# Unpacking the two edge counts of each PSUM cell: from scaled rounding on the Scalar engine to an integer copy with mask and shift on the Vector engine

A Trainium2 kernel in raw Bass, reviewed for correctness before it was run.

## The reference

~~~python
import numpy as np
import jax
import jax.numpy as jnp
def _softmax(x, axis=-1):
    return jax.nn.softmax(x, axis=axis)
def _gelu(x):
    return jax.nn.gelu(x, approximate=True)
def _silu(x):
    return jax.nn.silu(x)
def _sigmoid(x):
    return jax.nn.sigmoid(x)
def _layernorm(x, axis=-1, eps=1e-05):
    m = jnp.mean(x, axis=axis, keepdims=True)
    v = jnp.var(x, axis=axis, keepdims=True)
    return (x - m) / jnp.sqrt(v + eps)
def _scatter_add(tgt, idx, src, axis=0):
    return tgt.at[idx].add(src)
def _segment_sum(src, seg, n):
    return jax.ops.segment_sum(src, seg, n)
kernel_name = 'mk_gnn_ffn_d1_gnn_r32_2cafde'
def setup_inputs(seed: int=0):
    np.random.seed(seed)
    _w = jnp.asarray
    def _rec_inputs():
        import jax
        import jax.numpy as jnp
        _gk = jax.random.key(seed)
        x = -6.415e-05 + 1 * jax.random.normal(jax.random.fold_in(_gk, 1), (625, 512), jnp.float32)
        src = jax.random.randint(jax.random.fold_in(_gk, 2), (10000,), 0, 625, jnp.int32)
        dst = jnp.minimum((625 * jax.random.uniform(jax.random.fold_in(_gk, 3), (10000,)) ** 2.0).astype(jnp.int32), 19999)
        _o = jnp.argsort(dst, stable=True)
        src = src[_o]
        dst = dst[_o]
        return (x, src, dst)
    x, src, dst = _rec_inputs()
    def _L0_gnn_setup():
        import jax, jax.numpy as jnp
        import numpy as np
        N = 625
        E_RAND = 4375
        D_IN = 512
        D_OUT = 512
        SLOPE = 0.2
        key = jax.random.key(seed)
        k1, k2, k3, k4 = jax.random.split(key, 4)
        nodes = jax.random.normal(k1, (N, D_IN), dtype=jnp.float32)
        ei = jax.random.randint(k2, (2, E_RAND), 0, N, dtype=jnp.int64)
        loops = jnp.arange(N, dtype=jnp.int64)
        edge_index = jnp.concatenate([ei, jnp.stack([loops, loops])], axis=1)
        W = jax.random.normal(k3, (D_IN, D_OUT), dtype=jnp.float32) * (1.0 / np.sqrt(D_IN))
        b_w = jnp.zeros((D_OUT,), dtype=jnp.float32)
        a = jax.random.normal(k4, (2 * D_OUT,), dtype=jnp.float32) * (1.0 / np.sqrt(2 * D_OUT))
        b_a = jnp.zeros((), dtype=jnp.float32)
        return {'nodes': nodes, 'edge_index': edge_index, 'W': W, 'b_w': b_w, 'a': a, 'b_a': b_a}
    _L0_gnn_all = _L0_gnn_setup()
    _L0_gnn_in = {k: v for k, v in _L0_gnn_all.items() if k in ('W', 'b_w', 'a', 'b_a')}
    del _L0_gnn_all
    def _L0_ffn_setup():
        import jax, jax.numpy as jnp
        import numpy as np
        DIM, DEPTH, MULT = (512, 3, 4)
        E = 2 ** DEPTH
        HID = MULT * DIM
        B, S = (4, 1024)
        def _leaf_probs(flat_x, rw, rb):
            n_tok = flat_x.shape[0]
            leaf = jnp.ones((n_tok, 1), dtype=flat_x.dtype)
            for d in range(DEPTH):
                off, n = (2 ** d - 1, 2 ** d)
                logits = flat_x @ rw[off:off + n].T + rb[off:off + n]
                p = jax.nn.sigmoid(logits)
                leaf = (leaf[:, :, None] * jnp.stack([1.0 - p, p], axis=2)).reshape(n_tok, 2 * n)
            return leaf
        key = jax.random.key(seed)
        ks = jax.random.split(key, 7)
        sd = 1.0 / np.sqrt(DIM)
        sh = 1.0 / np.sqrt(HID)
        return {'x': jax.random.normal(ks[0], (B, S, DIM), dtype=jnp.float32), 'rw': jax.random.normal(ks[1], (E - 1, DIM), dtype=jnp.float32) * sd, 'rb': jax.random.normal(ks[2], (E - 1,), dtype=jnp.float32) * sd, 'w1': jax.random.normal(ks[3], (E, DIM, HID), dtype=jnp.float32) * sd, 'b1': jax.random.normal(ks[4], (E, HID), dtype=jnp.float32) * sd, 'w2': jax.random.normal(ks[5], (E, HID, DIM), dtype=jnp.float32) * sh, 'b2': jax.random.normal(ks[6], (E, DIM), dtype=jnp.float32) * sh}
    _L0_ffn_all = _L0_ffn_setup()
    _L0_ffn_in = {k: v for k, v in _L0_ffn_all.items() if k in ('rw', 'rb', 'w1', 'b1', 'w2', 'b2')}
    del _L0_ffn_all
    return {'x': x, 'src': src, 'dst': dst, 'L0_gnn_W': _L0_gnn_in['W'], 'L0_gnn_b_w': _L0_gnn_in['b_w'], 'L0_gnn_a': _L0_gnn_in['a'], 'L0_gnn_b_a': _L0_gnn_in['b_a'], 'L0_ffn_rw': _L0_ffn_in['rw'], 'L0_ffn_rb': _L0_ffn_in['rb'], 'L0_ffn_w1': _L0_ffn_in['w1'], 'L0_ffn_b1': _L0_ffn_in['b1'], 'L0_ffn_w2': _L0_ffn_in['w2'], 'L0_ffn_b2': _L0_ffn_in['b2']}
def reference(x, src, dst, L0_gnn_W, L0_gnn_b_w, L0_gnn_a, L0_gnn_b_a, L0_ffn_rw, L0_ffn_rb, L0_ffn_w1, L0_ffn_b1, L0_ffn_w2, L0_ffn_b2):
    import jax
    import jax.numpy as jnp
    def _L0_gnn_ref(nodes, edge_index, W, b_w, a, b_a):
        import jax, jax.numpy as jnp
        import numpy as np
        N = 625
        E_RAND = 4375
        D_IN = 512
        D_OUT = 512
        SLOPE = 0.2
        h = nodes @ W + b_w
        src = edge_index[0]
        dst = edge_index[1]
        s_dst = h @ a[:D_OUT]
        s_src = h @ a[D_OUT:]
        e = jax.nn.leaky_relu(s_dst[dst] + s_src[src] + b_a, negative_slope=SLOPE)
        w = jnp.exp(e)
        denom = jax.ops.segment_sum(w, dst, num_segments=N)
        alpha = w / denom[dst]
        out = jax.ops.segment_sum(alpha[:, None] * h[src], dst, num_segments=N)
        return out
    def _L0_ffn_ref(x, rw, rb, w1, b1, w2, b2):
        import jax, jax.numpy as jnp
        import numpy as np
        DIM, DEPTH, MULT = (512, 3, 4)
        E = 2 ** DEPTH
        HID = MULT * DIM
        B, S = (4, 1024)
        def _leaf_probs(flat_x, rw, rb):
            n_tok = flat_x.shape[0]
            leaf = jnp.ones((n_tok, 1), dtype=flat_x.dtype)
            for d in range(DEPTH):
                off, n = (2 ** d - 1, 2 ** d)
                logits = flat_x @ rw[off:off + n].T + rb[off:off + n]
                p = jax.nn.sigmoid(logits)
                leaf = (leaf[:, :, None] * jnp.stack([1.0 - p, p], axis=2)).reshape(n_tok, 2 * n)
            return leaf
        b, s, dim = x.shape
        flat_x = x.reshape(b * s, dim)
        leaf_probs = _leaf_probs(flat_x, rw, rb)
        h = jnp.einsum('nd,edh->neh', flat_x, w1) + b1[None]
        h = jax.nn.gelu(h, approximate=False)
        y = jnp.einsum('neh,ehd->ned', h, w2) + b2[None]
        out = jnp.einsum('ned,ne->nd', y, leaf_probs)
        return out.reshape(b, s, dim)
    edge_index = jnp.stack([src, dst])
    x = x + _L0_gnn_ref(_layernorm(x, axis=-1), edge_index, L0_gnn_W, L0_gnn_b_w, L0_gnn_a, L0_gnn_b_a)
    x = x + _L0_ffn_ref(_layernorm(x, axis=-1)[None], L0_ffn_rw, L0_ffn_rb, L0_ffn_w1, L0_ffn_b1, L0_ffn_w2, L0_ffn_b2)[0]
    return x
_drawn_inputs = setup_inputs
def setup_inputs(seed=0):
    import zlib
    import numpy as np
    out = dict(_drawn_inputs(seed))
    spreads = {'L0_gnn_b_w': (0.0, 0.1)}
    factors = {'L0_ffn_rb': 8.0, 'L0_ffn_b1': 4.556, 'L0_ffn_b2': 6.472}
    for name, (base, spread) in spreads.items():
        noise = np.random.default_rng([zlib.crc32(name.encode()), seed]).standard_normal(out[name].shape)
        drawn = base * np.exp(spread * noise) if base else spread * noise
        out[name] = jnp.asarray(drawn.astype(out[name].dtype))
    for name, factor in factors.items():
        out[name] = (out[name] * factor).astype(out[name].dtype)
    return out
~~~

## The kernel before

This version passed the check below.

Parts that the change does not touch are left out, as marked.

~~~python
from contextlib import ExitStack
import concourse.bass as bass
from concourse import mybir
ALU = mybir.AluOpType
ACT = mybir.ActivationFunctionType
F32 = mybir.dt.float32
F32R = mybir.dt.float32r
F16 = mybir.dt.float16
I32 = mybir.dt.int32
P = 128
N = 625
TB = 125
NB = N // TB
D = 512
DK = D // P
E = 8
HID = 2048
HT = HID // P
CW = 512
CH = HID // CW
TC = CW // P
NP = N + 1
HALVES = ((0, 314), (314, 312))
ROUND_DOWN = 0.4375
UNITS = 2 * HT
PIECES = DK + TC
EPS = 1e-5
SLOPE = 0.2
FLT_MAX = 3.4028234663852886e38
EDGES = 10000
EC = EDGES // TB
LO_N = 313
OW = 314
SW = 626
FIELD = 4096.0
FIELD_BITS = 12
STEP = 4
OH_STEPS = 3
GROUPS = (7, 7, 6)
ACT_ROWS = (1, 1, 2, 2, 2, 1, 1, 0, 0) + (1,) * 10 + (0,)
WARM_UP = 9
CONSTS = 8
assert sum(GROUPS) * STEP == EC and max(GROUPS) * STEP * TB < FIELD
def gnn_ffn_kernel(nc, x, src, dst, w_gnn, b_w, a_vec, b_a, rw_t, rb, w1, b1_t, w2, b2, out):
    with ExitStack() as ctx:
        def sb(scope, name, shape, dt=F32):
            return scope.enter_context(nc.sbuf_tensor(name, shape, dt))
        def sem(name):
            return ctx.enter_context(nc.semaphore(name))
        y_ps = ctx.enter_context(nc.psum_tensor("y_ps", [P, NB, 512], F32))
        r_ps = ctx.enter_context(nc.psum_tensor("r_ps", [P, 3, 512], F32))
# ... lines 52 to 73 left out
        with ExitStack() as gnn:
            wg_raw = w_raw[0][:, 0:DK, :]
            count = sb(gnn, "count", [TB, NB, 2, OW], I32)
            hg_hi = sb(gnn, "hg_hi", [TB, NB, D], F32R)
            hg_lo = sb(gnn, "hg_lo", [TB, NB, D], F32R)
# ... lines 79 to 92 left out
            scratch = ex_sl[:, 0, 0:D]
            diag = ex_sl[:, 1, 0:N].rearrange("p (b n) -> p b n", b=NB)
            ones_f = sb(gnn, "ones_f", [TB, TB])
            iota_src = sb(gnn, "iota_src", [TB, SW], F16)
            edge_i = sb(gnn, "edge_i", [TB, 2, EC], I32)
            edge_f = sb(gnn, "edge_f", [TB, 2, EC])
            upper = sb(gnn, "upper", [TB, EC])
            dst_lo = sb(gnn, "dst_lo", [TB, EC])
            dst_val = sb(gnn, "dst_val", [TB, EC])
            dst_lo_neg = sb(gnn, "dst_lo_neg", [TB, EC])
            dst_val_neg = sb(gnn, "dst_val_neg", [TB, EC])
            distance = sb(gnn, "distance", [TB, 2, OW], F16)
            neg_mean = sb(gnn, "neg_mean", [TB, NB])
            shift = sb(gnn, "shift", [TB, NB])
            count_up = sb(gnn, "count_up", [TB, NB, OW], I32)
            count_dn = sb(gnn, "count_dn", [TB, NB, OW], I32)
            den = sb(gnn, "den", [TB, NB])
            den_safe = sb(gnn, "den_safe", [TB, NB])
            rden = sb(gnn, "rden", [TB, NB])
            with ExitStack() as early:
                wg_hi = sb(early, "wg_hi", [P, DK, D], F32R)
                wg_lo = sb(early, "wg_lo", [P, DK, D], F32R)
                oh_src = sb(early, "oh_src", [TB, OH_STEPS * STEP, SW], F16)
                oh_dst = sb(early, "oh_dst", [TB, OH_STEPS * STEP, OW], F16)
            with ExitStack() as late:
                attn_hi = sb(late, "attn_hi", [TB, NB, NP], F32R)
                attn_lo = sb(late, "attn_lo", [TB, NB, NP], F32R)
        w_raw.append(sb(ctx, "w_raw1", [P, PIECES, CW]))
        w_hi.append(sb(ctx, "w_hi1", [P, PIECES, CW], F32R))
# ... lines 122 to 137 left out
        dve_seq = sem("dve_seq")
        ve_ready = sem("ve_ready")
        rstd_ready = sem("rstd_ready")
        xn_ready = sem("xn_ready")
        tp_done = sem("tp_done")
        xt_hi_ready = sem("xt_hi_ready")
        xt_ready = sem("xt_ready")
        wg_hi_ready = sem("wg_hi_ready")
        wg_ready = sem("wg_ready")
        hg_done = sem("hg_done")
        oh_ready = sem("oh_ready")
        oh_far_ready = sem("oh_far_ready")
        distance_ready = sem("distance_ready")
        oh_used = sem("oh_used")
        count_up_ready = sem("count_up_ready")
        up_added = sem("up_added")
        dn_added = sem("dn_added")
        keys_ready = sem("keys_ready")
        counts_read = sem("counts_read")
        shift_ready = sem("shift_ready")
        hg_ready = sem("hg_ready")
        hg_hi_ready = sem("hg_hi_ready")
        hg_lo_ready = sem("hg_lo_ready")
        rb_ready = sem("rb_ready")
        tree_done = sem("tree_done")
        tree_read = sem("tree_read")
        cnt_done = sem("cnt_done")
        scores_ready = sem("scores_ready")
        diag_ready = sem("diag_ready")
        sbc_done = sem("sbc_done")
        sbc_copied = sem("sbc_copied")
        ex_max = sem("ex_max")
        ex_ready = sem("ex_ready")
# ... lines 171 to 235 left out
        def _(pool):
# ... lines 237 to 242 left out
            pool.memset(minus_half[:], -0.5).then_inc(consts_ready, 1)
            pool.memset(ones_f[:], 1.0).then_inc(consts_ready, 1)
            pool.memset(xt_hi[:, :, N:NP].bitcast(F32), 0.0).then_inc(consts_ready, 1)
            pool.memset(xt_lo[:, :, N:NP].bitcast(F32), 0.0).then_inc(consts_ready, 1)
            pool.memset(rwt[:], 0.0).then_inc(consts_ready, 1)
            pool.memset(e_neg_t[:, N:NP], 0.0).then_inc(consts_ready, 1)
            pool.memset(s_bc[:, N:NP], 0.0).then_inc(consts_ready, 1)
            pool.wait_ge(consts_ready, CONSTS)
            pool.wait_ge(ve_ready, 1)
            pool.tensor_tensor(rstd[:], var_eps[:], minus_half[:], ALU.pow).then_inc(rstd_ready, 1)
            for k in range(DK):
                pool.wait_ge(wg_hi_ready, k + 1)
                pool.tensor_tensor(wg_lo[:, k, :], wg_raw[:, k, :], wg_hi[:, k, :].bitcast(F32),
                                   ALU.subtract).then_inc(wg_ready, 1)
            for jb in range(NB):
                pool.wait_ge(count_up_ready, jb + 1)
                pool.tensor_copy(count[:, jb, 1, :], count_up[:, jb, :]).then_inc(up_added, 1)
            def weight_lo(*pieces):
                for m in pieces:
                    pool.wait_ge(w_hi_ready, m + 1)
                    pool.tensor_tensor(w_lo[0][:, m, :], w_raw[0][:, m, :], w_hi[0][:, m, :].bitcast(F32),
                                       ALU.subtract).then_inc(w_ready, 1)
            for b in range(NB):
                pool.wait_ge(hg_hi_ready, b + 1)
                pool.tensor_tensor(hg_lo[:, b, :], h[:, b % 2, :], hg_hi[:, b, :].bitcast(F32),
                                   ALU.subtract).then_inc(hg_lo_ready, 1)
                if b >= 1:
                    weight_lo(2 * b - 2, 2 * b - 1)
            pool.wait_ge(rt_hi_ready, 1)
            pool.tensor_tensor(rwt_lo[:], rwt[:], rwt_hi[:].bitcast(F32), ALU.subtract).then_inc(rt_ready, 1)
            for gr in (1, 2):
                for jb in range(NB):
                    pool.wait_ge(up_added, NB * (gr - 1) + jb + 1)
                    pool.wait_ge(count_up_ready, NB * gr + jb + 1)
                    pool.tensor_tensor(count[:, jb, 1, :], count[:, jb, 1, :], count_up[:, jb, :],
                                       ALU.add).then_inc(up_added, 1)
                    pool.wait_ge(counts_read, NB * gr + jb + 1)
                    if gr == 2:
                        pool.wait_ge(dn_added, jb + 1)
                    pool.tensor_tensor(count[:, jb, 0, :], count[:, jb, 0, :], count_dn[:, jb, :],
                                       ALU.add).then_inc(dn_added, 1)
            for b in range(NB):
                pool.wait_ge(ve_ready, 2 + b)
                pool.tensor_tensor(rstd[:, b:b + 1], var_eps[:, b:b + 1], minus_half[:, b:b + 1],
                                   ALU.pow).then_inc(rstd_ready, 1)
                if b < NB - 1:
                    pool.wait_ge(rstd_ready, 2 + b)
                    pool.tensor_tensor(shift[:, b:b + 1], neg_mean[:, b:b + 1], rstd[:, b:b + 1],
                                       ALU.mult).then_inc(shift_ready, 1)
        @block.scalar
        def _(act):
            def normalize(b):
                act.activation(xn[:, b, :], acc[:, b, :], ACT.Identity, bias=shift[:, b:b + 1],
                               scale=rstd[:, b:b + 1]).then_inc(xn_ready, 1)
            def transposed_hi(*blocks):
                for i in blocks:
                    b = i % NB
                    act.wait_ge(tp_done, i + 1)
                    act.activation(xt_hi[:, :, b * TB:(b + 1) * TB],
                                   r_ps[:, TP_BANK[i], 0:DK * TB].rearrange("p (k n) -> p k n", k=DK),
                                   ACT.Copy).then_inc(xt_hi_ready, 1)
            def far(*steps):
                for i in steps:
                    if i >= OH_STEPS:
                        act.wait_ge(oh_used, i - (OH_STEPS - 1))
                    for r in range(ACT_ROWS[i]):
                        n = sum(ACT_ROWS[:i]) + r
                        c = STEP - ACT_ROWS[i] + r
                        col = slice(STEP * i + c, STEP * i + c + 1)
                        if n >= 2:
                            act.wait_ge(oh_far_ready, n - 1)
                        act.activation(distance[:, n % 2, :], iota_src[:, 0:OW], ACT.Abs,
                                       bias=dst_lo_neg[:, col]).then_inc(distance_ready, 1)
                        act.wait_ge(distance_ready, n + 1)
                        act.activation(oh_dst[:, i % OH_STEPS * STEP + c, :], distance[:, n % 2, :], ACT.Relu,
                                       bias=dst_val[:, col], scale=dst_val_neg[:, col]).then_inc(oh_far_ready, 1)
            def upper_count(gr, jb):
                if jb < NB - 1:
                    act.wait_ge(cnt_done, (NB - 1) * gr + jb + 1)
                else:
                    act.wait_ge(oh_used, sum(GROUPS[:gr + 1]))
                if gr >= 1 and jb == 0:
                    act.wait_ge(counts_read, NB * gr)
                    act.wait_ge(up_added, NB * gr)
                act.activation(count_up[:, jb, :], y_ps[0:TB, jb, 0:OW], ACT.Copy, scale=1.0 / FIELD,
                               bias=-ROUND_DOWN).then_inc(count_up_ready, 1)
            def upper_counts(gr):
                for jb in range(NB):
                    upper_count(gr, jb)
            def attention_hi(jb):
                act.wait_ge(attn_ready, jb + 1)
                act.activation(attn_hi[:, jb, :], ex_lin[:, jb, :], ACT.Copy).then_inc(attn_hi_ready, 1)
            def weight_hi(*pieces):
                for m in pieces:
                    act.activation(w_hi[0][:, m, :], w_raw[0][:, m, :], ACT.Copy).then_inc(w_hi_ready, 1)
            def h_hi_part(b):
                act.wait_ge(hg_ready, b + 1)
                act.activation(hg_hi[:, b, :], h[:, b % 2, :], ACT.Copy).then_inc(hg_hi_ready, 1)
            def exponentials(jb):
                act.activation(ex_lin[:, jb, :], s_bc[:], ACT.Exp, bias=s_src_b[:, jb:jb + 1]).then_inc(ex_ready, 1)
                if jb >= 2:
                    act.wait_ge(ex_max, jb - 1)
                act.activation(ex_sl[:, jb % 2, :], s_bc[:], ACT.Exp, bias=s_src_s[:, jb:jb + 1],
                               scale=SLOPE).then_inc(ex_ready, 1)
            act.wait_ge(iota_ready, 1)
            act.wait_ge(keys_ready, 1)
            far(0, 1, 2, 3, 4, 5, 6)
            act.wait_ge(wg_in, 16)
            for k in range(DK):
                act.activation(wg_hi[:, k, :], wg_raw[:, k, :], ACT.Copy).then_inc(wg_hi_ready, 1)
            act.wait_ge(shift_ready, 1)
            for b in range(NB):
                normalize(b)
            transposed_hi(0, 1, 2)
            upper_counts(0)
            transposed_hi(3, 4)
            far(9, 10)
            act.wait_ge(w_in[0], 32)
            for b in range(NB):
                h_hi_part(b)
                if b >= 1:
                    weight_hi(2 * b - 2, 2 * b - 1)
                if b < NB - 1:
                    far(11 + b)
            act.wait_ge(ffn_vec_in, 48)
            act.activation(rwt_hi[:], rwt[:], ACT.Copy).then_inc(rt_hi_ready, 1)
            act.wait_ge(sbc_done, 1)
            act.wait_ge(consts_ready, CONSTS)
            act.activation(s_bc[:, 0:4 * TB], r_ps[0:TB, 1, 0:4 * TB], ACT.Copy).then_inc(sbc_copied, 1)
            act.activation(s_bc[:, 4 * TB:N], r_ps[0:TB, 2, 0:TB], ACT.Copy).then_inc(sbc_copied, 1)
            far(15)
            upper_counts(1)
            far(16)
            act.wait_ge(sbc_copied, 2)
            act.wait_ge(scores_ready, 1)
            exponentials(0)
            far(17)
            exponentials(1)
            far(18)
            for jb in range(2, NB):
                exponentials(jb)
            for jb in range(NB - 1):
                upper_count(2, jb)
            attention_hi(0)
            upper_count(2, NB - 1)
            for jb in range(1, NB):
                attention_hi(jb)
            for b in range(NB - 1):
                act.wait_ge(shift_ready, 2 + b)
                normalize(b)
                if 1 <= b <= 2:
                    transposed_hi(NB + b - 1)
                if b == 2:
                    transposed_hi(NB + 2)
            transposed_hi(NB + 3, NB + 4)
            act.wait_ge(rb_ready, 1)
            for hf, (n0, nw) in enumerate(HALVES):
                act.wait_ge(router_done, hf + 1)
                w = min(nw, N - n0)
                act.activation(e_neg_t[:, n0:n0 + w], y_ps[0:7, hf, 0:w], ACT.Exp, bias=rb_neg[:],
                               scale=-1.0).then_inc(e_neg_ready, 1)
            def expert(e, last):
                act.wait_ge(b1_ready, e + 1)
                for c in range(CH):
                    for t in range(TC):
                        j = TC * c + t
                        for hf, (n0, nw) in enumerate(HALVES):
# ... lines 410 to 413 left out
                            act.activation(g[:, j % 2, n0:n0 + nw], r_ps[:, u % 3, 0:nw], ACT.Gelu,
                                           bias=b1_now[:, j:j + 1]).then_inc(gelu_done, 1)
                        if last and c == CH - 1:
                            continue
                        for m in (2 * t, 2 * t + 1):
                            s = (c + 1) % 2
                            if m == 0:
                                act.wait_ge(w_in[s], e * (32 * CH // 2) + 32 * ((c + 1) // 2 + 1))
                            if c == CH - 1 and m == PIECES - 1:
                                act.wait_ge(gelu_done, e * UNITS + UNITS)
                            act.activation(w_hi[s][:, m, :], w_raw[s][:, m, :], ACT.Copy).then_inc(w_hi_ready, 1)
                if not last:
                    act.activation(b1_now[:], b1_sb[:, bass.ds(e * HT + HT, HT)], ACT.Copy).then_inc(b1_ready, 1)
            act.activation(b1_now[:], b1_sb[:, 0:HT], ACT.Copy).then_inc(b1_ready, 1)
            with act.Fori(0, E - 1) as e:
                expert(e, False)
            expert(E - 1, True)
        @block.vector
        def _(dve):
# ... lines 433 to 446 left out
                                  xt_hi[:, :, b * TB:(b + 1) * TB].bitcast(F32), ALU.subtract).then_inc(xt_ready, 1)
            def one_hot_step(i):
                if i >= OH_STEPS:
                    dve.wait_ge(oh_used, i - (OH_STEPS - 1))
                for c in range(STEP):
                    s = i % OH_STEPS * STEP + c
                    col = slice(i * STEP + c, i * STEP + c + 1)
                    one_hot = dve.tensor_scalar(oh_src[:, s, :], iota_src[:], edge_f[:, 0, col], None, ALU.is_equal)
                    if c >= STEP - ACT_ROWS[i]:
                        one_hot.then_inc(oh_ready, 1)
                        continue
                    dve.tensor_scalar(oh_dst[:, s, :], iota_src[:, 0:OW], dst_lo[:, col], dst_val[:, col],
                                      ALU.is_equal, ALU.mult).then_inc(oh_ready, 1)
            def lower_count(gr, jb):
                dve.wait_ge(count_up_ready, NB * gr + jb + 1)
                low = count[:, jb, 0, :] if gr == 0 else count_dn[:, jb, :]
                dve.scalar_tensor_tensor(low, count_up[:, jb, :], -FIELD, y_ps[0:TB, jb, 0:OW],
                                         ALU.mult, ALU.add).then_inc(counts_read, 1)
            def scores(b):
                dve.wait_ge(hg_done, b + 1)
                if b >= 2:
                    dve.wait_ge(hg_lo_ready, b - 1)
                dve.tensor_tensor(h[:, b % 2, :], r_ps[0:TB, (b + 2) % 3, :], bw_bc, ALU.add).then_inc(hg_ready, 1)
                dve.wait_ge(hg_ready, b + 1)
                for s, half in ((s_dst, 0), (s_src, 1)):
                    dve.tensor_tensor_reduce(out=scratch, in0=h[:, b % 2, :], in1=a_bc[:, half, :], scale=1.0,
                                             scalar=0.0, op0=ALU.mult, op1=ALU.add,
                                             accum_out=s[:, b:b + 1]).then_inc(dve_seq, 1)
                    dve.wait_ge(dve_seq, landed())
            def exp_max(jb):
                dve.wait_ge(ex_ready, 2 * jb + 2)
                dve.tensor_tensor(ex_lin[:, jb, :], ex_lin[:, jb, :], ex_sl[:, jb % 2, :], ALU.max).then_inc(ex_max, 1)
            dve.wait_ge(edges_in, 32)
            dve.tensor_copy(edge_f[:], edge_i[:]).then_inc(dve_seq, 1)
            dve.wait_ge(dve_seq, landed())
            dve.tensor_scalar(upper[:], edge_f[:, 1, :], float(LO_N), None, ALU.is_ge).then_inc(dve_seq, 1)
            dve.wait_ge(dve_seq, landed())
            dve.scalar_tensor_tensor(dst_lo[:], upper[:], -float(LO_N), edge_f[:, 1, :], ALU.mult,
                                     ALU.add).then_inc(dve_seq, 1)
            landed()
            dve.tensor_scalar(dst_val[:], upper[:], FIELD - 1.0, 1.0, ALU.mult, ALU.add).then_inc(dve_seq, 1)
            landed()
            dve.wait_ge(dve_seq, seq[0])
            dve.tensor_scalar(dst_lo_neg[:], dst_lo[:], -1.0, None, ALU.mult)
            dve.tensor_scalar(dst_val_neg[:], dst_val[:], -1.0, None, ALU.mult).then_inc(keys_ready, 1)
            dve.wait_ge(iota_ready, 1)
            one_hot_step(0)
# ... lines 494 to 500 left out
            dve.wait_ge(dve_seq, seq[0])
            for b in range(NB):
                dve.bn_aggr(moments[:, b, :], stats[:, b, :]).then_inc(dve_seq, 1)
                landed()
            dve.wait_ge(dve_seq, seq[0])
            dve.tensor_scalar(var_eps[:], moments[:, :, 1], EPS, None, ALU.add).then_inc(ve_ready, 1)
            one_hot_step(5)
            dve.wait_ge(rstd_ready, 1)
            dve.scalar_tensor_tensor(shift[:], moments[:, :, 0], -1.0, rstd[:], ALU.mult, ALU.mult).then_inc(shift_ready, 1)
            one_hot_step(6)
            one_hot_step(7)
            one_hot_step(8)
            for b in range(3):
                transposed_lo(b)
            for jb in range(NB):
                lower_count(0, jb)
            transposed_lo(3)
            transposed_lo(4)
            dve.wait_ge(vec_in, 64)
            one_hot_step(9)
            for b in range(NB):
                scores(b)
                if b < NB - 1:
                    one_hot_step(10 + b)
            for b in range(NB):
                dve.tensor_scalar(diag[:, b, :], ident[0:TB, 0:TB], s_dst[:, b:b + 1], None,
                                  ALU.mult).then_inc(diag_ready, 1)
            dve.tensor_scalar(s_src_b[:], s_src[:], ba_bc[:, 0:1], None, ALU.add).then_inc(dve_seq, 1)
            dve.wait_ge(dve_seq, landed())
            dve.tensor_scalar(s_src_s[:], s_src_b[:], SLOPE, None, ALU.mult).then_inc(scores_ready, 1)
            one_hot_step(14)
            one_hot_step(15)
            for jb in range(NB):
                lower_count(1, jb)
            one_hot_step(16)
            one_hot_step(17)
            exp_max(0)
            one_hot_step(18)
            exp_max(1)
            one_hot_step(19)
            for jb in range(2, NB):
                exp_max(jb)
            def weights(jb):
                dve.wait_ge(up_added, 2 * NB + jb + 1)
                dve.wait_ge(dn_added, NB + jb + 1)
                w = ex_lin[:, jb, :].rearrange("p (f n) -> p f n", f=2)
                dve.scalar_tensor_tensor(w, w, FLT_MAX, count[:, jb, :, 0:LO_N], ALU.min, ALU.mult).then_inc(attn_ready, 1)
            def weights_lo(jb):
                dve.wait_ge(attn_hi_ready, jb + 1)
                dve.tensor_tensor(attn_lo[:, jb, :], ex_lin[:, jb, :], attn_hi[:, jb, :].bitcast(F32),
                                  ALU.subtract).then_inc(attn_lo_ready, 1)
            dve.wait_ge(dn_added, NB)
            lower_count(2, 0)
            for jb in range(NB):
                if jb + 1 < NB:
                    lower_count(2, jb + 1)
                if jb == 1:
                    dve.wait_ge(oh_used, sum(GROUPS))
                if jb >= 1:
                    weights_lo(jb - 1)
                weights(jb)
            weights_lo(NB - 1)
            dve.wait_ge(ffn_vec_in, 48)
            dve.tensor_scalar(rb_neg[:], rb_col[:], -1.0, None, ALU.mult).then_inc(rb_ready, 1)
            def second_layernorm(b):
                dve.wait_ge(agg_done, b + 1)
                dve.scalar_tensor_tensor(acc[:, b, :], y_ps[0:TB, b, :], rden[:, b:b + 1], acc[:, b, :],
                                         ALU.mult, ALU.add).then_inc(y_added, 1)
                dve.wait_ge(y_added, b + 1)
                layernorm_stats(b)
                if b < NB - 1:
                    dve.tensor_scalar(neg_mean[:, b:b + 1], moments[:, b, 0:1], -1.0, None, ALU.mult)
                dve.tensor_scalar(var_eps[:, b:b + 1], moments[:, b, 1:2], EPS, None, ALU.add).then_inc(ve_ready, 1)
            def denominators(first, last):
                blocks = slice(first, last)
                dve.wait_ge(den_read, last)
                dve.scalar_tensor_tensor(den_safe[:, blocks], den[:, blocks], 0.0, den[:, blocks],
                                         ALU.is_equal, ALU.add).then_inc(dve_seq, 1)
                dve.wait_ge(dve_seq, landed())
                dve.reciprocal(rden[:, blocks], den_safe[:, blocks]).then_inc(dve_seq, 1)
# ... lines 581 to 587 left out
            dve.wait_ge(den_done, NB)
            for ib in (3, 4):
                dve.tensor_copy(den[:, ib:ib + 1], r_ps[0:TB, 0, 2 * ib:2 * ib + 1]).then_inc(den_read, 1)
            denominators(3, NB)
            second_layernorm(3)
# ... lines 593 to 597 left out
            dve.tensor_scalar(xn[:, NB - 1, :], acc[:, NB - 1, :], moments[:, NB - 1, 0:1], rstd[:, NB - 1:NB],
                              ALU.subtract, ALU.mult).then_inc(xn_ready, 1)
            transposed_lo(NB + 4)
            def leaf_probabilities():
                dve.wait_ge(tree_done, 1)
                dve.tensor_scalar(one_plus[:], y_ps[0:TB, 2, 0:8 * NB].rearrange("p (b n) -> p b n", b=NB)[:, :, 0:7], 1.0,
                                  None, ALU.add).then_inc(tree_read, 1)
                dve.wait_ge(tree_read, 1)
                dve.reciprocal(prob[:, :, :, 1], one_plus[:]).then_inc(dve_seq, 1)
                dve.wait_ge(dve_seq, landed())
                dve.tensor_scalar(prob[:, :, :, 0], prob[:, :, :, 1], -1.0, 1.0, ALU.mult, ALU.add).then_inc(dve_seq, 1)
                dve.wait_ge(dve_seq, landed())
                for m in range(4):
                    dve.tensor_tensor(pair[:, :, m], prob[:, :, 0, m // 2], prob[:, :, 1 + m // 2, m % 2],
                                      ALU.mult).then_inc(dve_seq, 1)
                    landed()
                dve.wait_ge(dve_seq, seq[0])
                for n in range(E):
                    dve.tensor_tensor(leaf[:, :, n], pair[:, :, n // 2], prob[:, :, 3 + n // 2, n % 2],
                                      ALU.mult).then_inc(dve_seq, 1)
                    landed()
                dve.wait_ge(dve_seq, seq[0])
            def expert(e, first, last):
                for c in range(CH):
                    for t in range(TC):
                        j = TC * c + t
                        for hf, (n0, nw) in enumerate(HALVES):
                            u = 2 * j + hf
                            cols = slice(n0, n0 + nw)
                            dve.wait_ge(gelu_done, e * UNITS + u + 1)
                            if hf == 0 and j >= 2:
                                dve.wait_ge(l2_done, e * (HT - 1) + j - 1)
                            dve.tensor_copy(h_hi[:, j % 2, cols], g[:, j % 2, cols]).then_inc(h_hi_ready, 1)
                            dve.wait_ge(h_hi_ready, e * UNITS + u + 1)
                            dve.tensor_tensor(h_lo[:, j % 2, cols], g[:, j % 2, cols],
                                              h_hi[:, j % 2, cols].bitcast(F32), ALU.subtract).then_inc(h_ready, 1)
                        if first and j == 0:
                            leaf_probabilities()
                        if 2 <= j < 2 + NB:
# ... lines 637 to 640 left out
                            dve.scalar_tensor_tensor(acc[:, b, :], b2_bc[:, bass.ds(e, 1), :].rearrange("p e d -> p (e d)"),
                                                     leaf[:, b, bass.ds(e, 1)], acc[:, b, :],
                                                     ALU.mult, ALU.add).then_inc(b2_added, 1)
                        if last and c == CH - 1:
                            continue
                        for m in (2 * t, 2 * t + 1):
# ... lines 647 to 651 left out
                for b in range(NB):
                    dve.wait_ge(y_done, e * NB + b + 1)
                    dve.scalar_tensor_tensor(acc[:, b, :], y_ps[0:TB, b, :], leaf[:, b, bass.ds(e, 1)], acc[:, b, :],
                                             ALU.mult, ALU.add).then_inc(y_added, 1)
            expert(0, True, False)
            with dve.Fori(1, E - 1) as e:
# ... lines 658 to 660 left out
        def _(pe):
# ... lines 662 to 672 left out
            def count_chunk(i, c, jb, start=False, stop=False):
                s = i % OH_STEPS * STEP + c
                return pe.matmul(y_ps[0:TB, jb, 0:OW], oh_src[:, s, jb * TB:(jb + 1) * TB], oh_dst[:, s, :],
                                 start=start, stop=stop)
            def count_first_step():
                for c in range(STEP):
                    pe.wait_ge(oh_ready, c + 1)
                    if c == STEP - ACT_ROWS[0]:
                        pe.wait_ge(oh_far_ready, ACT_ROWS[0])
                    for jb in range(NB):
                        m = count_chunk(0, c, jb, start=c == 0)
                m.then_inc(oh_used, 1)
            def count_steps(*steps, gr, first=False, last=False):
                i = steps[-1]
                pe.wait_ge(oh_ready, (i + 1) * STEP)
                pe.wait_ge(oh_far_ready, sum(ACT_ROWS[:i + 1]))
                for jb in range(NB):
                    if gr >= 1 and first:
                        pe.wait_ge(counts_read, NB * (gr - 1) + jb + 1)
                    for i in steps:
                        for c in range(STEP):
                            m = count_chunk(i, c, jb, start=first and c == 0, stop=last and i == steps[-1] and c == STEP - 1)
                    if last and jb < NB - 1:
                        m.then_inc(cnt_done, 1)
                m.then_inc(oh_used, len(steps))
            def hidden_graph(b):
                if b == 0:
                    pe.wait_ge(wg_ready, DK)
                if b < 3:
                    pe.wait_ge(xt_ready, b + 3)
                else:
                    pe.wait_ge(hg_ready, b - 2)
                for k in range(DK):
# ... lines 706 to 714 left out
            for i in range(1, 6):
                count_steps(i, gr=0)
            for b in range(3):
                transpose_block(b)
            count_steps(6, gr=0, last=True)
            for b in (3, 4):
                pe.wait_ge(xt_ready, b - 2)
                transpose_block(b)
            for b in range(NB):
                hidden_graph(b)
                count_steps(7 + b, gr=1, first=b == 0)
            count_steps(12, gr=1)
            pe.wait_ge(hg_ready, NB - 1)
            for b in range(NB):
# ... lines 729 to 731 left out
            m.then_inc(sbc_done, 1)
            count_steps(13, gr=1, last=True)
            count_steps(14, gr=2, first=True)
            for i in range(15, 18):
                count_steps(i, gr=2)
            count_steps(18, 19, gr=2, last=True)
            def attend(ib, jb, parts):
                cols = slice(ib * TB, (ib + 1) * TB)
                if 0 in parts:
                    pe.matmul(y_ps[0:TB, ib, :], attn_hi[:, jb, cols], hg_hi[:, jb, :], start=jb == 0, stop=False)
                    m = pe.matmul(y_ps[0:TB, ib, :], attn_hi[:, jb, cols], hg_lo[:, jb, :], start=False, stop=False)
                if 1 in parts:
                    m = pe.matmul(y_ps[0:TB, ib, :], attn_lo[:, jb, cols], hg_hi[:, jb, :], start=False,
                                  stop=jb == NB - 1)
                return m
            def denominator(ib, jb, out_ap):
                return pe.matmul(out_ap, ex_lin[:, jb, ib * TB:(ib + 1) * TB], ones_f[:, 0:2],
                                 start=jb == 0, stop=jb == NB - 1)
            pe.wait_ge(hg_lo_ready, NB)
            pe.wait_ge(sbc_copied, 2)
            for jb in range(NB):
                pe.wait_ge(attn_ready, jb + 1)
                for ib in range(3):
                    m = denominator(ib, jb, r_ps[0:TB, ib, 0:2])
                    if jb == NB - 1:
                        m.then_inc(den_done, 1)
                pe.wait_ge(attn_hi_ready, jb + 1)
                for ib in range(3):
                    pe.wait_ge(counts_read, 2 * NB + ib + 1)
                    attend(ib, jb, (0,))
                pe.wait_ge(attn_lo_ready, jb + 1)
                for ib in range(3):
                    m = attend(ib, jb, (1,))
                    if jb == NB - 1:
                        m.then_inc(agg_done, 1)
            pe.wait_ge(den_read, 3)
            for ib in (3, 4):
                for jb in range(NB):
                    m = denominator(ib, jb, r_ps[0:TB, 0, 2 * ib:2 * ib + 2])
                m.then_inc(den_done, 1)
            pe.wait_ge(counts_read, 3 * NB)
            for jb in range(NB):
                m = attend(3, jb, (0, 1))
            m.then_inc(agg_done, 1)
            transpose_block(NB)
            transpose_block(NB + 1)
            for jb in range(NB):
                if jb == 3:
                    pe.wait_ge(den_read, NB)
                    transpose_block(NB + 2)
                m = attend(4, jb, (0, 1))
            m.then_inc(agg_done, 1)
            def router(hf):
                n0, nw = HALVES[hf]
                pe.wait_ge(y_added, hf + 1)
                for k in range(DK):
                    cols = slice(n0, n0 + nw)
                    m = product(y_ps[:, hf, 0:nw], (rwt_hi[:, k, :], rwt_lo[:, k, :]),
                                (xt_hi[:, k, cols], xt_lo[:, k, cols]), k == 0, k == DK - 1)
                m.then_inc(router_done, 1)
            pe.wait_ge(xt_ready, NB + 1)
            transpose_block(NB + 3)
            def tree():
                pe.wait_ge(y_added, 3)
                pe.wait_ge(e_neg_ready, 2)
                for b in range(NB):
                    m = pe.transpose(y_ps[0:TB, 2, 8 * b:8 * b + 7], e_neg_t[:, b * TB:(b + 1) * TB], ident[0:7, 0:7])
                m.then_inc(tree_done, 1)
            def hidden(e, j, halves=(0, 1)):
# ... lines 801 to 814 left out
            def output(e, j):
# ... lines 816 to 821 left out
                for b in range(NB):
                    cols = slice(b * TB, (b + 1) * TB)
                    m = product(y_ps[0:TB, b, :], (h_hi[:, j % 2, cols], h_lo[:, j % 2, cols]),
                                (w_hi[s][:, DK + t, :], w_lo[s][:, DK + t, :]), j == 0, j == HT - 1)
                    if j == HT - 1:
# ... lines 827 to 850 left out
TP_BANK = (0, 1, 2, 0, 1, 1, 2, 0, 1, 2)
def kernel(x, src, dst, L0_gnn_W, L0_gnn_b_w, L0_gnn_a, L0_gnn_b_a, L0_ffn_rw, L0_ffn_rb, L0_ffn_w1, L0_ffn_b1,
# ... lines 853 to 866 left out
    for name, value in ins.items():
        value = np.ascontiguousarray(value)
        arrays[f"in_{name}"] = value
        args[name] = nc.dram_tensor(f"in_{name}", value.shape, mybir.dt.from_np(value.dtype), kind="ExternalInput").ap()
    args["out"] = nc.dram_tensor("out_x", (N, D), F32, kind="ExternalOutput").ap()
# ... lines 872 to 875 left out
~~~

## The change

Each PSUM cell of the edge histogram holds two counts, the lower one in units of 1 and the upper one in units of 4096. The Scalar engine now copies the packed sum once into an int32 SBUF buffer, and that copy alone frees the PSUM bank. The Vector engine then takes the lower count with a bitwise AND and the upper count with a logical right shift. Group 0 goes straight into `count`, so the Pool copy disappears and Pool only adds groups 1 and 2, with `packed_ready`, `dn_ready`, `up_ready`, `up_added` and `dn_added` ordering the stages.

~~~diff
--- before.py
+++ after.py
@@ -20,9 +20,8 @@
 CH = HID // CW
 TC = CW // P
 NP = N + 1
 HALVES = ((0, 314), (314, 312))
-ROUND_DOWN = 0.4375
 UNITS = 2 * HT
 PIECES = DK + TC
 EPS = 1e-5
 SLOPE = 0.2
@@ -103,9 +102,9 @@
             dst_val_neg = sb(gnn, "dst_val_neg", [TB, EC])
             distance = sb(gnn, "distance", [TB, 2, OW], F16)
             neg_mean = sb(gnn, "neg_mean", [TB, NB])
             shift = sb(gnn, "shift", [TB, NB])
-            count_up = sb(gnn, "count_up", [TB, NB, OW], I32)
+            packed = sb(gnn, "packed", [TB, NB, OW], I32)
             count_dn = sb(gnn, "count_dn", [TB, NB, OW], I32)
             den = sb(gnn, "den", [TB, NB])
             den_safe = sb(gnn, "den_safe", [TB, NB])
             rden = sb(gnn, "rden", [TB, NB])
@@ -148,13 +147,14 @@
         oh_ready = sem("oh_ready")
         oh_far_ready = sem("oh_far_ready")
         distance_ready = sem("distance_ready")
         oh_used = sem("oh_used")
-        count_up_ready = sem("count_up_ready")
+        up_ready = sem("up_ready")
+        dn_ready = sem("dn_ready")
         up_added = sem("up_added")
         dn_added = sem("dn_added")
         keys_ready = sem("keys_ready")
-        counts_read = sem("counts_read")
+        packed_ready = sem("packed_ready")
         shift_ready = sem("shift_ready")
         hg_ready = sem("hg_ready")
         hg_hi_ready = sem("hg_hi_ready")
         hg_lo_ready = sem("hg_lo_ready")
@@ -253,11 +253,8 @@
             for k in range(DK):
                 pool.wait_ge(wg_hi_ready, k + 1)
                 pool.tensor_tensor(wg_lo[:, k, :], wg_raw[:, k, :], wg_hi[:, k, :].bitcast(F32),
                                    ALU.subtract).then_inc(wg_ready, 1)
-            for jb in range(NB):
-                pool.wait_ge(count_up_ready, jb + 1)
-                pool.tensor_copy(count[:, jb, 1, :], count_up[:, jb, :]).then_inc(up_added, 1)
             def weight_lo(*pieces):
                 for m in pieces:
                     pool.wait_ge(w_hi_ready, m + 1)
                     pool.tensor_tensor(w_lo[0][:, m, :], w_raw[0][:, m, :], w_hi[0][:, m, :].bitcast(F32),
@@ -271,15 +268,15 @@
             pool.wait_ge(rt_hi_ready, 1)
             pool.tensor_tensor(rwt_lo[:], rwt[:], rwt_hi[:].bitcast(F32), ALU.subtract).then_inc(rt_ready, 1)
             for gr in (1, 2):
                 for jb in range(NB):
-                    pool.wait_ge(up_added, NB * (gr - 1) + jb + 1)
-                    pool.wait_ge(count_up_ready, NB * gr + jb + 1)
-                    pool.tensor_tensor(count[:, jb, 1, :], count[:, jb, 1, :], count_up[:, jb, :],
+                    pool.wait_ge(up_ready, NB * gr + jb + 1)
+                    if gr == 2:
+                        pool.wait_ge(up_added, jb + 1)
+                        pool.wait_ge(dn_added, jb + 1)
+                    pool.tensor_tensor(count[:, jb, 1, :], count[:, jb, 1, :], packed[:, jb, :],
                                        ALU.add).then_inc(up_added, 1)
-                    pool.wait_ge(counts_read, NB * gr + jb + 1)
-                    if gr == 2:
-                        pool.wait_ge(dn_added, jb + 1)
+                    pool.wait_ge(dn_ready, NB * gr + jb + 1)
                     pool.tensor_tensor(count[:, jb, 0, :], count[:, jb, 0, :], count_dn[:, jb, :],
                                        ALU.add).then_inc(dn_added, 1)
             for b in range(NB):
                 pool.wait_ge(ve_ready, 2 + b)
@@ -315,21 +312,19 @@
                                        bias=dst_lo_neg[:, col]).then_inc(distance_ready, 1)
                         act.wait_ge(distance_ready, n + 1)
                         act.activation(oh_dst[:, i % OH_STEPS * STEP + c, :], distance[:, n % 2, :], ACT.Relu,
                                        bias=dst_val[:, col], scale=dst_val_neg[:, col]).then_inc(oh_far_ready, 1)
-            def upper_count(gr, jb):
+            def take_counts(gr, jb):
                 if jb < NB - 1:
                     act.wait_ge(cnt_done, (NB - 1) * gr + jb + 1)
                 else:
                     act.wait_ge(oh_used, sum(GROUPS[:gr + 1]))
-                if gr >= 1 and jb == 0:
-                    act.wait_ge(counts_read, NB * gr)
-                    act.wait_ge(up_added, NB * gr)
-                act.activation(count_up[:, jb, :], y_ps[0:TB, jb, 0:OW], ACT.Copy, scale=1.0 / FIELD,
-                               bias=-ROUND_DOWN).then_inc(count_up_ready, 1)
-            def upper_counts(gr):
-                for jb in range(NB):
-                    upper_count(gr, jb)
+                if jb == 0 and gr == 1:
+                    act.wait_ge(up_ready, NB)
+                    act.wait_ge(dn_ready, NB)
+                if jb == 0 and gr == 2:
+                    act.wait_ge(up_added, NB)
+                act.activation(packed[:, jb, :], y_ps[0:TB, jb, 0:OW], ACT.Copy).then_inc(packed_ready, 1)
             def attention_hi(jb):
                 act.wait_ge(attn_ready, jb + 1)
                 act.activation(attn_hi[:, jb, :], ex_lin[:, jb, :], ACT.Copy).then_inc(attn_hi_ready, 1)
             def weight_hi(*pieces):
@@ -353,9 +348,10 @@
             act.wait_ge(shift_ready, 1)
             for b in range(NB):
                 normalize(b)
             transposed_hi(0, 1, 2)
-            upper_counts(0)
+            for jb in range(NB):
+                take_counts(0, jb)
             transposed_hi(3, 4)
             far(9, 10)
             act.wait_ge(w_in[0], 32)
             for b in range(NB):
@@ -370,9 +366,10 @@
             act.wait_ge(consts_ready, CONSTS)
             act.activation(s_bc[:, 0:4 * TB], r_ps[0:TB, 1, 0:4 * TB], ACT.Copy).then_inc(sbc_copied, 1)
             act.activation(s_bc[:, 4 * TB:N], r_ps[0:TB, 2, 0:TB], ACT.Copy).then_inc(sbc_copied, 1)
             far(15)
-            upper_counts(1)
+            for jb in range(NB):
+                take_counts(1, jb)
             far(16)
             act.wait_ge(sbc_copied, 2)
             act.wait_ge(scores_ready, 1)
             exponentials(0)
@@ -381,11 +378,11 @@
             far(18)
             for jb in range(2, NB):
                 exponentials(jb)
             for jb in range(NB - 1):
-                upper_count(2, jb)
+                take_counts(2, jb)
             attention_hi(0)
-            upper_count(2, NB - 1)
+            take_counts(2, NB - 1)
             for jb in range(1, NB):
                 attention_hi(jb)
             for b in range(NB - 1):
                 act.wait_ge(shift_ready, 2 + b)
@@ -457,12 +454,20 @@
                         continue
                     dve.tensor_scalar(oh_dst[:, s, :], iota_src[:, 0:OW], dst_lo[:, col], dst_val[:, col],
                                       ALU.is_equal, ALU.mult).then_inc(oh_ready, 1)
             def lower_count(gr, jb):
-                dve.wait_ge(count_up_ready, NB * gr + jb + 1)
+                dve.wait_ge(packed_ready, NB * gr + jb + 1)
                 low = count[:, jb, 0, :] if gr == 0 else count_dn[:, jb, :]
-                dve.scalar_tensor_tensor(low, count_up[:, jb, :], -FIELD, y_ps[0:TB, jb, 0:OW],
-                                         ALU.mult, ALU.add).then_inc(counts_read, 1)
+                dve.tensor_scalar(low, packed[:, jb, :], int(FIELD) - 1, None, ALU.bitwise_and).then_inc(dn_ready, 1)
+            def upper_count(gr, jb):
+                up = count[:, jb, 1, :] if gr == 0 else packed[:, jb, :]
+                dve.wait_ge(dn_ready, NB * gr + jb + 1)
+                dve.tensor_scalar(up, packed[:, jb, :], FIELD_BITS, None, ALU.logical_shift_right).then_inc(up_ready, 1)
+            def unpack(gr):
+                for jb in range(NB):
+                    lower_count(gr, jb)
+                for jb in range(NB):
+                    upper_count(gr, jb)
             def scores(b):
                 dve.wait_ge(hg_done, b + 1)
                 if b >= 2:
                     dve.wait_ge(hg_lo_ready, b - 1)
@@ -511,10 +516,9 @@
             one_hot_step(7)
             one_hot_step(8)
             for b in range(3):
                 transposed_lo(b)
-            for jb in range(NB):
-                lower_count(0, jb)
+            unpack(0)
             transposed_lo(3)
             transposed_lo(4)
             dve.wait_ge(vec_in, 64)
             one_hot_step(9)
@@ -529,10 +533,9 @@
             dve.wait_ge(dve_seq, landed())
             dve.tensor_scalar(s_src_s[:], s_src_b[:], SLOPE, None, ALU.mult).then_inc(scores_ready, 1)
             one_hot_step(14)
             one_hot_step(15)
-            for jb in range(NB):
-                lower_count(1, jb)
+            unpack(1)
             one_hot_step(16)
             one_hot_step(17)
             exp_max(0)
             one_hot_step(18)
@@ -540,9 +543,9 @@
             one_hot_step(19)
             for jb in range(2, NB):
                 exp_max(jb)
             def weights(jb):
-                dve.wait_ge(up_added, 2 * NB + jb + 1)
+                dve.wait_ge(up_added, NB + jb + 1)
                 dve.wait_ge(dn_added, NB + jb + 1)
                 w = ex_lin[:, jb, :].rearrange("p (f n) -> p f n", f=2)
                 dve.scalar_tensor_tensor(w, w, FLT_MAX, count[:, jb, :, 0:LO_N], ALU.min, ALU.mult).then_inc(attn_ready, 1)
             def weights_lo(jb):
@@ -550,15 +553,18 @@
                 dve.tensor_tensor(attn_lo[:, jb, :], ex_lin[:, jb, :], attn_hi[:, jb, :].bitcast(F32),
                                   ALU.subtract).then_inc(attn_lo_ready, 1)
             dve.wait_ge(dn_added, NB)
             lower_count(2, 0)
+            upper_count(2, 0)
             for jb in range(NB):
                 if jb + 1 < NB:
                     lower_count(2, jb + 1)
                 if jb == 1:
                     dve.wait_ge(oh_used, sum(GROUPS))
                 if jb >= 1:
                     weights_lo(jb - 1)
+                if jb + 1 < NB:
+                    upper_count(2, jb + 1)
                 weights(jb)
             weights_lo(NB - 1)
             dve.wait_ge(ffn_vec_in, 48)
             dve.tensor_scalar(rb_neg[:], rb_col[:], -1.0, None, ALU.mult).then_inc(rb_ready, 1)
@@ -687,9 +693,9 @@
                 pe.wait_ge(oh_ready, (i + 1) * STEP)
                 pe.wait_ge(oh_far_ready, sum(ACT_ROWS[:i + 1]))
                 for jb in range(NB):
                     if gr >= 1 and first:
-                        pe.wait_ge(counts_read, NB * (gr - 1) + jb + 1)
+                        pe.wait_ge(packed_ready, NB * (gr - 1) + jb + 1)
                     for i in steps:
                         for c in range(STEP):
                             m = count_chunk(i, c, jb, start=first and c == 0, stop=last and i == steps[-1] and c == STEP - 1)
                     if last and jb < NB - 1:
@@ -756,9 +762,9 @@
                     if jb == NB - 1:
                         m.then_inc(den_done, 1)
                 pe.wait_ge(attn_hi_ready, jb + 1)
                 for ib in range(3):
-                    pe.wait_ge(counts_read, 2 * NB + ib + 1)
+                    pe.wait_ge(packed_ready, 2 * NB + ib + 1)
                     attend(ib, jb, (0,))
                 pe.wait_ge(attn_lo_ready, jb + 1)
                 for ib in range(3):
                     m = attend(ib, jb, (1,))
@@ -768,9 +774,9 @@
             for ib in (3, 4):
                 for jb in range(NB):
                     m = denominator(ib, jb, r_ps[0:TB, 0, 2 * ib:2 * ib + 2])
                 m.then_inc(den_done, 1)
-            pe.wait_ge(counts_read, 3 * NB)
+            pe.wait_ge(packed_ready, 3 * NB)
             for jb in range(NB):
                 m = attend(3, jb, (0, 1))
             m.then_inc(agg_done, 1)
             transpose_block(NB)
~~~

## The check

The check is the build for the chip, then a run in the instruction-level simulator with its race detector on. The run must end, and the outputs must be finite and agree with the reference within bounds. The ways it can end:

A. it passes
B. a data race: two accesses to the same memory (SBUF, PSUM or DRAM) that nothing orders, a PSUM bank conflict among them
C. a semaphore race: a wait that different increments can meet, or an increment or clear that is not ordered with a wait and can change what the wait sees
D. deadlock or hang: instructions wait on each other for ever, whether the build finds the cycle, the simulator stops, or the run times out
E. NaN or inf turns up in an output or on the way
F. wrong values: finite, but they differ from the reference by more than the check allows
G. a read of memory that was never written or still holds another tile's data, or an access out of bounds
H. the build refuses the kernel: no space, an operand or instruction that the hardware rules do not allow, or a check of the builder such as low-precision accumulation
I. the chip stops the program with an error

## The review, before the run

**Reuse of `packed` (most risk).** ACT writes it in three groups, DVE reads it twice per group, DVE shifts it in place in groups 1 and 2, and Pool reads the shifted values.
- Group 1 overwrite: ACT waits `up_ready >= 5` and `dn_ready >= 5`, which covers both DVE reads of every group 0 block.
- Group 2 overwrite: ACT waits `up_added >= NB`. The group 0 Pool copy is gone, so the first five increments are now group 1's adds. Each add waited for `up_ready`, and each shift waited for `dn_ready`, so all group 1 readers are covered.
- In-place shift: `dve.wait_ge(dn_ready, NB * gr + jb + 1)` puts the mask of the same block first. That mask had already waited for `packed_ready`.

**`count` and `count_dn`.**
- DVE writes both halves of `count` in group 0. Pool's group 1 adds wait `up_ready >= 5+jb+1` and `dn_ready >= 5+jb+1`, so the initial values have landed.
- Pool's group 2 adds wait `up_added >= jb+1` and `dn_added >= jb+1`, so Pool's own earlier write is ordered by a semaphore.
- `count_dn` is rewritten in group 2 only after `dve.wait_ge(dn_added, NB)`.

**Totals.**
- `packed_ready`, `dn_ready` and `up_ready` each reach 15; `up_added` and `dn_added` reach 10.
- `weights` now waits `up_added >= NB + jb + 1`, at most 10. A leftover `2 * NB` would have hung; it was changed.
- Each of these semaphores has one incrementing engine, in program order, so no wait can be met by a different increment.

**PSUM.**
- DVE no longer reads `y_ps` for counts, so `packed_ready` is the right release.
- PE's first step of groups 1 and 2 waits `NB * (gr - 1) + jb + 1`. Attention waits `2 * NB + ib + 1` for banks 0–2 and `3 * NB` for the rest.
- ACT reads bank `jb < 4` after `cnt_done`, and bank 4 after `oh_used` of 7, 14 or 20. No bank is shared in flight, which the Trainium skill's PSUM page requires per bank and quadrant.
- Lost transitive order through `counts_read`: `r_ps` reuse still has `xt_ready`, `hg_ready`, `hg_lo_ready` and `sbc_copied`.

**Deadlock.**
- Group 0: `unpack(0)` needs five ACT copies, which precede `transposed_hi(3, 4)`; DVE's `transposed_lo(3)` comes after the unpack.
- Group 1: `one_hot_step(15)` needs `oh_used >= 13`, met by step 12 on PE, before ACT's copies are needed.
- Group 2: `weights(0)` needs Pool's block 0, whose mask and shift come before it. `lower_count(2, 1)` needs the second copy, which ACT issues before `attention_hi(0)`. `lower_count(2, 4)` needs `take_counts(2, NB - 1)`, which waits behind `attention_hi(0)`, hence `weights(0)`. `upper_count(2, jb + 1)` always runs one trip before the `weights` that needs it. No cycle.

**Numerics.**
- A group holds at most 28 × 125 = 3500 edges, so the low field stays below 4096 and the sum is at most 3500 × 4096 = 14,336,000, below 2^24. The fp32 sum and the int32 copy are exact, and non-negative.
- The Trainium skill's page on DVE scalar operands and raw-bit mode says AND and logical shifts are exact on the 32-bit lane. Input and output are both I32, and the immediates are Python ints (`int(FIELD) - 1`, `FIELD_BITS`).
- Pool's adds are all int32, as before. All 314 columns are written before any read.

**Space and aliases.** `packed` has the size of `count_up`, so the layout does not move. One semaphore is added on balance. The final `weights` still follows every access to `packed`, so later reuse of the region is guarded as before.

**Least trust:** the immediate of the two bitwise `tensor_scalar` calls. If 4095 were encoded as a float pattern, the mask would be wrong; the ints and I32 operands argue against that. Omitted lines could also still name a removed semaphore, though nothing visible suggests it.

Chances: A 87%, B 3%, C 1%, D 2%, E 0.5%, F 3%, G 0.5%, H 2.5%, I 0.5%.

Forecast: A

## The result

The version passed the check.

## An earlier try

An earlier version of this change deadlocked:

~~~text
DeadlockException: Deadlock detected!
simulate(): machine quiescent with 29 timeline(s) still parked — deadlock:
  core 0 I-1137: parked on SemWait { wait: SyncWait { sync_type: semaphore, id: 128, ant_name: Some("up_added"), wait_mode: sem_ge_imm, wait_value: Some(11), wait_reg: None }, receive_overhead_ns: 11 }
  core 0 I-234: parked on SemWait { wait: SyncWait { sync_type: semaphore, id: 126, ant_name: Some("up_ready"), wait_mode: sem_ge_imm, wait_value: Some(13), wait_reg: None }, receive_overhead_ns: 8 }
  core 0 I-2664: parked on DeviceAcquire { device: Engine { engine: PE, component: WAIT_STAGE }, role: OTHER, parts: DeviceParts { mask: 65535, mode: 0 } }
  core 0 I-2664: parked on SemWait { wait: SyncWait { sync_type: semaphore, id: 146, ant_name: Some("attn_ready"), wait_mode: sem_ge_imm, wait_value: Some(1), wait_reg: None }, receive_overhead_ns: 29 }
  core 0 I-2665: parked on DeviceAcquire { device: Engine { engine: PE, component: WAIT_STAGE }, role: OTHER, parts: DeviceParts { mask: 65535, mode: 0 } }
  core 0 I-2666: parked on DeviceAcquire { device: Engine { engine: PE, component: WAIT_STAGE }, role: OTHER, parts: DeviceParts { mask: 65535, mode: 0 } }
[cut]
~~~

From that version to this one:

~~~diff
--- before.py
+++ after.py
@@ -538,19 +538,19 @@
             one_hot_step(16)
             one_hot_step(17)
             exp_max(0)
             one_hot_step(18)
             exp_max(1)
             one_hot_step(19)
             for jb in range(2, NB):
                 exp_max(jb)
             def weights(jb):
-                dve.wait_ge(up_added, 2 * NB + jb + 1)
+                dve.wait_ge(up_added, NB + jb + 1)
                 dve.wait_ge(dn_added, NB + jb + 1)
                 w = ex_lin[:, jb, :].rearrange("p (f n) -> p f n", f=2)
                 dve.scalar_tensor_tensor(w, w, FLT_MAX, count[:, jb, :, 0:LO_N], ALU.min, ALU.mult).then_inc(attn_ready, 1)
             def weights_lo(jb):
                 dve.wait_ge(attn_hi_ready, jb + 1)
                 dve.tensor_tensor(attn_lo[:, jb, :], ex_lin[:, jb, :], attn_hi[:, jb, :].bitcast(F32),
                                   ALU.subtract).then_inc(attn_lo_ready, 1)
             dve.wait_ge(dn_added, NB)
             lower_count(2, 0)
~~~

## Why

**The total of `up_added` (decided by the earlier try).** The old Pool loop that copied group 0 also incremented `up_added` five times. With it gone, only `for gr in (1, 2):` increments it, so it stops at 10. The earlier version differed from this one in a single line, `dve.wait_ge(up_added, 2 * NB + jb + 1)`, and it deadlocked.

The two main waiters, in code order:
- DVE runs `lower_count(2, 0)`, `upper_count(2, 0)`, then in trip 0 `lower_count(2, 1)`, `upper_count(2, 1)`, `weights(0)`. At that point `up_ready` is 12. The parked wait for `up_added` 11 is 2·5+0+1, which is `weights(0)`. No wait on that semaphore outside `weights` asks for more than 5.
- Pool's group 2 comes after all of group 1. It has added blocks 0 and 1 and stands at `pool.wait_ge(up_ready, NB * gr + jb + 1)` with value 13, block 2. `up_added` is then 5+2 = 7.

The shift that would make `up_ready` 13 is `upper_count(2, 2)` in DVE's trip 1, after `weights(0)`. So DVE waits for Pool and Pool for DVE. Even without that circle, 11 lies above the final total of 10. PE, parked on `attn_ready` 1, is downstream of `weights(0)`.

The fixed wait `NB + jb + 1` asks `weights(0)` for 6. Pool reaches it from block 0 of group 2, whose mask and shift are already issued. The last wait asks for 10, exactly the total.

**One buffer, three engines.** ACT fills `packed`, DVE masks it and then shifts it in place, and Pool adds the shifted block.
- Mask before shift: `dve.wait_ge(dn_ready, NB * gr + jb + 1)`. With the order swapped in groups 1 and 2, the mask would read shifted data (not run).
- Refill for group 1: ACT waits `up_ready` and `dn_ready` at 5, both DVE readers of group 0.
- Refill for group 2: `act.wait_ge(up_added, NB)`. The sixth increment is block 0 of group 2, so five means all of group 1's adds. Had the group 0 copy stayed, the same 5 would have been met by it, and ACT could overwrite blocks Pool had not read (not run).

**`count` and `count_dn`.** DVE's group 0 writes precede Pool's first adds through `up_ready` and `dn_ready`, starting at 6. Pool's second adds wait for its own first ones through `up_added` and `dn_added` at `jb + 1`. `dve.wait_ge(dn_added, NB)` guards the rewriting of `count_dn`.

**PSUM release.** `take_counts` is now the only reader of the packed sums in `y_ps`. PE starts a group on `NB * (gr - 1) + jb + 1` of `packed_ready`, so the bank is free while the unpacking is still going on. Releasing on anything earlier than the copy's completion would let `start=True` overwrite unread sums (not run).

**Numbers.** A group has at most 28·125 = 3500 edges. The lower field stays under 4096 and the packed sum under 14,336,001, below 2^24, so the fp32 sum and the int32 copy are exact. A mask encoded as the float 4095.0 would be 0x457FF000, whose low twelve bits are zero, and every lower count would be lost (not run). The pass shows the integer pattern was used in the simulator.

**Not settled.** No run isolates the buffer waits: none was removed on its own. The pass shows that the set satisfied the simulator and its race detector, not that each one is needed. The deadlock report is cut, so most of the 29 parked timelines are not seen. Nothing shown measures speed.

## On a chip

No run on a chip is shown, so the AND and shift with immediates on int32 are proved only in the simulator. The Trainium skill's page on DVE scalar operands and raw-bit mode says that such operations are exact on the 32-bit lane and take an immediate as a raw pattern, which supports the same result there. Whether the move of work from Pool and PSUM to the Vector engine is faster rests on nothing shown.

## The review in hindsight

The forecast was right. The step that decided it was recounting totals after the Pool copy was deleted: "`up_added` and `dn_added` reach 10", followed by "A leftover `2 * NB` would have hung; it was changed." The earlier try is exactly that leftover, and its report shows a wait for 11.

The deadlock walk of group 2 also held: it placed each shift one trip before the `weights` that needs it, which matches the parked values 11 and 13.

The place given least trust, the immediate of the bitwise calls, turned out sound in the simulator; the pass agrees with the argument from the Python ints and the I32 operands.

One weak spot is that "later reuse of the region is guarded as before" was stated without quoting a wait. The waits behind its reason exist: `weights` waits `up_added` and `dn_added` for its block, and Pool brings both to those values after its last reads of that block of `packed` and `count_dn`. What the later users of the region wait for is not all in the lines shown. The pass agrees with the statement.

## What to carry to other kernels

When a change deletes a producer step, recount the final total of every semaphore that step incremented, and compare it with the largest wait value left in the code; here a total of 10 against waits for 11 to 15 was enough to deadlock. Do the same for the small waits, because the value that used to mean "group 0 copied" now means "group 1 added". In a parked-timeline report, turn each wait value back into its loop indices with the wait's own formula; where one wait alone can ask for that value, that places the waiting engine without running anything.
